# A change to a kernel

A Trainium2 kernel in raw Bass. Each change is traced through the code before it is run; then its result is given, and at the end why.

## The inputs

From the reference program:

~~~python
kernel_name = 'mk_early_fusion_embed_d1_tok_img1024_r4_a88a71'
~~~

The reference program's inputs, by name, type and shape:

~~~text
x: float32 [8, 64, 256, 4]
x_txt: int32 [8, 128]
L0_tok_Wq_w: float32 [64, 64]
L0_tok_Wq_b: float32 [64]
L0_tok_Wk_w: float32 [64, 64]
L0_tok_Wk_b: float32 [64]
L0_tok_Wv_w: float32 [64, 64]
L0_tok_Wv_b: float32 [64]
L0_tok_w_bias: float32 [256, 256]
L0_tok_out_w: float32 [256, 256]
L0_tok_out_b: float32 [256]
L0_tok_ln_g: float32 [256]
L0_tok_ln_b: float32 [256]
L0_tok_local_mask: bool [256, 256]
L0_txt_W_E: float32 [50257, 256]
L0_attn_Wq: float32 [256, 256]
L0_attn_bq: float32 [256]
L0_attn_Wk: float32 [256, 256]
L0_attn_bk: float32 [256]
L0_attn_Wv: float32 [256, 256]
L0_attn_bv: float32 [256]
L0_attn_Wo: float32 [256, 256]
L0_attn_bo: float32 [256]
L0_attn_emb_rel_k: float32 [1, 9, 16]
L0_attn_emb_rel_v: float32 [1, 9, 16]
L0_ffn_Wg: float32 [8, 256, 256]
L0_ffn_Wu: float32 [8, 256, 256]
L0_ffn_Wd: float32 [8, 256, 256]
L0_ffn_Wr: float32 [256, 8]
L0_ffn_temperature: float32 [1]
~~~

## The kernel

This version passes the check below. Parts that the changes do not touch are left out, as marked.

~~~python
from contextlib import ExitStack
import numpy as np
import concourse.bass as bass
from concourse import mybir
F32 = mybir.dt.float32
F32R = mybir.dt.float32r
BF16 = mybir.dt.bfloat16
I32 = mybir.dt.int32
U8 = mybir.dt.uint8
ALU = mybir.AluOpType
ACT = mybir.ActivationFunctionType
AX = mybir.AxisListType.X
P = 128
NB = 8
F, L, H = 64, 256, 4
E = H * F
KT = E // P
TXT = 128
T = L + TXT
TT = T // P
IT = L // P
AH, AD = 16, 16
WIN = 4
NJ = 2 * WIN + 1
NE = 8
FI = 256
FT = FI // P
SLOTS = 6
KST = SLOTS * AD
Q_PART = [0, 0, 1, 0, 2, 1]
K_PART = [0, 1, 0, 2, 0, 1]
BL = 64
WD_ = BL + 2 * WIN
ROW = WD_ * AH
BT = 64
WB = BT + 2 * WIN
ROWB = WB * AH
RJ = NJ * AH
BPITCH = BL * ROW + BL * AH
LEAD = 8192
BAND = LEAD + (T // BL) * BPITCH + 8192
PAD = WIN
TP = T + 2 * PAD
GRP = 4
PTS = 6
VC = AD + 1
EPS = 1e-5
ITEMS = AH * TT // 2
WINS = P // BL
N_LOADS = (9, 4, 13 + P // AD + NJ)
N_ZERO = 7
N_CONSTS = 8
FILL_MIX = [("residual", 0), ("mix_in", 0), ("turn_x2", 0), ("mix_sums", 0), ("router", 1),
            ("mix_out", 0), ("router_zone", 1), ("mix_norm", 1), ("router_rank", 2),
            ("norm_stats", 2), ("router_pick", 1), ("turn_norm", 2), ("project_qk", 0),
            ("project_rel", 1), ("project_v", 12)]
FILL_MAXIMA = [1, 1, 0, 0, 2, 0, 1, 1, 0, 2, 0, 0, 2, 0, 0, 2, 1, 0, 1, 1, 0, 2, 1, 0]
FILL_NEGATE = 3
FILL_OUT = [("turn_outputs", 3), ("turn_weights", 2), ("rel_values", 2), ("turn_attn", 3)]
R_DIST = 4
ZONE_LO = float(np.float32(0.5 - np.log(4.0 / 3.0)))
ZONE_HI = 0.5
CENTER = float(np.float32(1.0 / np.e))
class Signal:
    def __init__(self, sem, n, unit=1, first=0):
        self.sem, self.n, self.unit, self.first = sem, n, unit, first
    def at(self, b, k):
        return b * (self.n * self.unit) + k * self.unit + self.first
def fusion_block(nc, a, out):
    ctx = ExitStack()
    def sb(name, shape, dt=F32):
        return ctx.enter_context(nc.sbuf_tensor(name, shape, dt))
    def ps(name, shape, dt=F32):
        return ctx.enter_context(nc.psum_tensor(name, shape, dt))
    def sem(name):
        return ctx.enter_context(nc.semaphore(name))
    def sig(name, n, unit=1, first=0):
        return Signal(sem(name), n, unit, first)
    with ctx:
        ident = sb("ident", [P, P])
        ident_b = sb("ident_b", [P, P], BF16)
        head_of_row = sb("head_of_row", [P, KT, AH])
        head_of_rel = sb("head_of_rel", [P, AH])
        earlier = sb("earlier", [P, NE, NE])
        wkv = sb("wkv", [F + 1, 2 * F])
        wq_t = sb("wq_t", [F + 1, F])
# ... lines 87 to 115 left out
        q_st = sb("q_st", [KST + 2, AH, T], BF16)
        k_st = sb("k_st", [KST + 2, AH, T], BF16)
        v_one = sb("v_one", [P, TT, AH, VC])
        bands = sb("bands", [P, TT, WD_, AH])
        maxima_sb = sb("maxima", [P, TT, AH])
        neg_max = sb("neg_max", [AH // 2, 2, T], BF16)
# ... lines 122 to 136 left out
        ZF = 8192
        Z = sb("scratch", [P, ZF])
        def zone(start, *dims, rows=P):
            n = int(np.prod(dims))
            v = Z[0:rows, start:start + n]
            names = "abcd"[:len(dims)]
            if len(dims) > 1:
                v = v.rearrange(f"p ({' '.join(names)}) -> p {' '.join(names)}",
                                **{c: d for c, d in zip(names[1:], dims[1:])})
            return v
# ... lines 147 to 169 left out
        BAND_AT = ZF - TT * ROWB // 2
        band_t = Z[:, BAND_AT:ZF].bitcast(BF16).rearrange("p (i w h) -> p i w h", i=TT, h=AH)
        S = ps("S", [P, 8, 512])
        O, G, U = S[:, 3], S[:, 6], S[:, 7]
        D = S[:, 4:6]
        REL_TILES = ((0, S[:, 0, 0:E]), (1, S[:, 2, 0:E]), (2, O[:, 0:E]))
        d_parts = nc.dram_tensor("d_parts", [6, E, T], BF16, kind="Internal").ap()
        d_neg = nc.dram_tensor("d_neg", [2, 2, AH // 2, T], BF16, kind="Internal").ap()
        d_band_t = nc.dram_tensor("d_band_t", [T * ROWB], BF16, kind="Internal").ap()
        d_band_s = nc.dram_tensor("d_band_s", [BAND], F32, kind="Internal").ap()
        d_band_w = nc.dram_tensor("d_band_w", [BAND], F32, kind="Internal").ap()
        def dram(t, offset, *dims):
            return bass.AP(tensor=t.tensor, offset=offset, ap=[list(d) for d in dims])
        loaded = [sem(f"loaded{g}") for g in range(3)]
        gu_loaded = [sem(f"gu_loaded{n}") for n in range(4)]
        wd_loaded, zeroed = sem("wd_loaded"), sem("zeroed")
        zero_ready, ones_ready, psum_clear = sem("zero_ready"), sem("ones_ready"), sem("psum_clear")
        mask_float, wb_masked, ew_exp = sem("mask_float"), sem("wb_masked"), sem("ew_exp")
# ... lines 188 to 191 left out
        idx_loaded = sig("idx_loaded", 1, 16)
        txt_loaded = sig("txt_loaded", 1, 16)
        mix_pe = sig("mix_pe", 7)
        mix_act = sig("mix_act", 3)
        mix_dve = sig("mix_dve", 11)
        hid_ready = sig("hid_ready", 5)
        mix_root, ln2_root, ln3_root = sig("mix_root", 2), sig("ln2_root", 2), sig("ln3_root", 2)
        ln2 = sig("ln2", 3 * TT)
        xt_pe, xt_act = sig("xt_pe", 2), sig("xt_act", 2)
        proj_pe = sig("proj_pe", 10)
        proj_act = sig("proj_act", 10)
        v_done = sig("v_done", TT)
        split = sig("split", 6)
        q_out, k_out = sig("q_out", 3, 16), sig("k_out", 3, 16)
        stacked = sig("stacked", 2 * SLOTS, 16)
        rel_t_out, rel_s_out = sig("rel_t_out", P // BT, 16), sig("rel_s_out", TT, 16)
        band_t_in, band_s_in = sig("band_t_in", 1, 16), sig("band_s_in", WINS, 16)
        max_pe = sig("max_pe", ITEMS)
        max_done = sig("max_done", ITEMS)
        neg_pe, neg_act, neg_dve = sig("neg_pe", 2), sig("neg_act", 2), sig("neg_dve", 2)
        neg_out, neg_in = sig("neg_out", 2, 16), [sig(f"neg_in{half}", 1, 16) for half in range(2)]
        sc_pe = sig("sc_pe", ITEMS)
        sc_add = sig("sc_add", WINS * ITEMS)
        exp_done = sig("exp_done", ITEMS)
        win_done = sig("win_done", WINS * AH // 2)
        pv_done = sig("pv_done", AH // GRP)
        o_copied = sig("o_copied", AH // GRP)
        win_out = sig("win_out", WINS, 16)
        relw_in = sig("relw_in", 3, 16)
        rw_pe, rw_act = sig("rw_pe", 2), sig("rw_act", 2)
        ot_pe = sig("ot_pe", TT)
        or_pe = sig("or_pe", TT)
        att_dve = sig("att_dve", 3 * TT + 1)
        at_pe, at_act = sig("at_pe", 2), sig("at_act", 2)
        wo_pe = sig("wo_pe", TT)
        hid_bo = sig("hid_bo", 1)
        res_ready = sig("res_ready", TT)
        ln3 = sig("ln3", 3 * TT)
        x2_pe, x2_hi_done, x2_lo_done = sig("x2_pe", 2), sig("x2_hi_done", 2), sig("x2_lo_done", 2)
        r_pe = sig("r_pe", 1)
        r_act = sig("r_act", 3)
        R_STEPS = 24
        r_dve = sig("r_dve", R_STEPS)
        gate_pe, up_pe = sig("gate_pe", NE * FT), sig("up_pe", NE * FT)
        silu_done = sig("silu_done", NE * FT)
        h_done = sig("h_done", NE * FT)
        down_pe = sig("down_pe", 2 * NE)
        acc_done = sig("acc_done", NE * TT, first=1)
        stored = sig("stored", 1, 16, first=16)
        units = [("gate", 0), ("up", 0), ("gate", 1), ("up", 1)]
        for e in range(NE):
            if e + 1 < NE:
                units += [("gate", 2 * e + 2), ("up", 2 * e + 2)]
            units += [("down", e, 0), ("down", e, 1)]
            if e + 1 < NE:
                units += [("gate", 2 * e + 3), ("up", 2 * e + 3)]
        after = {"up": "hidden", "down": "accumulate"}
        def tiles_of(n):
            h = 2 * (n // 3)
            return (((h, 0), (h, 1)), ((h, 2), (h + 1, 2)), ((h + 1, 0), (h + 1, 1)))[n % 3]
        def schedule(attention, ffn):
# ... lines 253 to 256 left out
            def flush():
                while late:
                    steps.append(late.pop(0))
            def fill(n):
                for _ in range(min(n, len(left))):
                    unit = left.pop(0)
                    flush()
                    if owed and unit[0] == "down" and unit[2]:
                        steps.append(owed.pop())
                    steps.append(unit)
                    if unit[0] in after:
                        late.append((after[unit[0]],) + unit[1:])
                        seen[unit[0]] += 1
# ... lines 270 to 284 left out
            for n in range(ITEMS):
                steps.append(("maxima", n))
                fill(FILL_MAXIMA[n])
                if n == ITEMS // 2 + 1:
                    flush()
# ... lines 290 to 295 left out
            owed[:] = [("negated", 1)]
            fill(FILL_NEGATE)
            flush()
            for n in range(ITEMS):
# ... lines 300 to 306 left out
            steps += [("values", last, i, dict(seen)) for i in range(TT)] + [("copy", last)]
            for name, n in FILL_OUT:
                steps.append((name,))
                fill(n)
# ... lines 311 to 318 left out
        LATE_STEPS = ("residual", "turn_x2", "router", "router_zone", "router_rank", "router_pick",
                      "gate", "up", "down", "hidden", "accumulate", "store")
        def rounds(engine, parts):
            def do(step, b, f):
                part = parts.get(step[0])
                if part is not None:
                    part(f if step[0] in LATE_STEPS else b, *step[1:])
            for s in schedule(True, False):
                do(s, 0, None)
            with engine.Fori(1, NB) as b:
                for s in schedule(True, True):
                    do(s, b, b - 1)
            for s in schedule(False, True):
                do(s, None, NB - 1)
        def acc_of(parts):
            return TT * (parts // 2) + 2 * (parts % 2)
        def expert_half(n):
            return slice(n % 2 * NE // 2, (n % 2 + 1) * NE // 2)
        def later(b):
            return not isinstance(b, int)
        block = ctx.enter_context(nc.Block())
        @block.sync
        def _(sp):
# ... lines 342 to 368 left out
                (neg_temp[:], a["L0_ffn_temperature"].partition_broadcast(P)),
            ]]
            emb_v = a["L0_attn_emb_rel_v"]
            for r in range(P // AD):
                groups[2].append((emb_k_rows[AD * r:AD * (r + 1)],
                                  a["L0_attn_emb_rel_k"].rearrange("o j d -> d (o j)")))
            for j in range(NJ):
                rows = slice(AH * j, AH * (j + 1)) if j < P // AH else slice(0, AH)
                at = emb_v_rows0 if j < P // AH else emb_v_rows1
                groups[2].append((at[rows], dram(emb_v, j * AD, (0, AH), (1, AD))))
            def load(g):
                assert len(groups[g]) == N_LOADS[g]
                with nc.allow_non_contiguous_dma(reason="small bias and embedding columns, once"):
                    for dst, src in groups[g]:
                        sp.dma_start(dst, src).then_inc(loaded[g], 16)
            load(0)
            def mix_in(b):
                if later(b):
                    sp.wait_ge(mix_pe.sem, mix_pe.at(b - 1, 7))
                    sp.wait_ge(txt_loaded.sem, txt_loaded.at(b - 1, 1))
                sp.dma_start(x_in[0:F, :, :], a["x"][b]).then_inc(x_loaded.sem, 16)
                sp.dma_start(txt_idx[:], a["txt_t"][b]).then_inc(idx_loaded.sem, 16)
                if not later(b):
                    load(1)
                    load(2)
                    sp.wait_ge(zero_ready, 1)
                    zero = bands[:].rearrange("p i w h -> p (i w h)")
                    n = T * ROWB // P
                    sp.dma_start(dram(d_band_t, 0, (n, P), (1, n)), zero.bitcast(BF16)[:, 0:n]
                                 ).then_inc(zeroed, 16)
                    n = TT * ROW
                    for d in (d_band_s, d_band_w):
                        for r0 in range(0, BAND, P * n):
                            rows = min(P, (BAND - r0) // n)
                            rest = min(BAND - r0 - rows * n, n) if rows < P else 0
                            sp.dma_start(dram(d, r0, (n, rows), (1, n)), zero[0:rows]).then_inc(zeroed, 16)
                            if rest:
                                sp.dma_start(dram(d, r0 + rows * n, (rest, 1), (1, rest)),
                                             zero[0:1, 0:rest]).then_inc(zeroed, 16)
            def load_experts(n, name, done):
                sp.dma_start(w_d[:, expert_half(n)], a[name][expert_half(n)].rearrange(
                    "e (k p) n -> p e k n", p=P)).then_inc(done, 16)
            def prepare(b):
                for n in range(2):
                    load_experts(n, "L0_ffn_Wg", gu_loaded[n])
            def weights(b):
                for n in range(4):
                    sp.wait_ge(gu_low, n + 1)
                    if n < 2:
                        load_experts(n, "L0_ffn_Wu", gu_loaded[2 + n])
                    else:
                        load_experts(n, "L0_ffn_Wd", wd_loaded)
            def project_rel(b):
                if not later(b):
                    sp.wait_ge(zeroed, N_ZERO * 16)
                def part_out(n, done, k, out):
                    sp.wait_ge(done.sem, done.at(b, k))
                    sp.dma_start(d_parts[n].rearrange("(m p) t -> p m t", p=P), parts[n]
                                 ).then_inc(out.sem, 16)
                def stack(st, base, order):
                    for n in range(SLOTS):
                        sp.dma_start(
                            st[AD * n:AD * (n + 1)],
                            d_parts[base + order[n]].rearrange("(h d) t -> d h t", d=AD)
                        ).then_inc(stacked.sem, 16)
                part_out(0, proj_act, 3, q_out)
                part_out(1, split, 2, q_out)
                part_out(2, split, 3, q_out)
                part_out(3, proj_act, 6, k_out)
                sp.wait_ge(proj_act.sem, proj_act.at(b, 10))
                for c in range(P // BT):
                    sp.dma_start(
                        dram(d_band_t, c * BT * ROWB, (ROWB + AH, BT), (P * ROWB, TT), (1, RJ)),
                        rel_log_b[c * BT:(c + 1) * BT]).then_inc(rel_t_out.sem, 16)
                part_out(4, split, 5, k_out)
                part_out(5, split, 6, k_out)
                if later(b):
                    sp.wait_ge(sc_pe.sem, sc_pe.at(b - 1, ITEMS))
                sp.wait_ge(q_out.sem, q_out.at(b, 3))
                stack(q_st, 0, Q_PART)
                sp.wait_ge(rel_t_out.sem, rel_t_out.at(b, P // BT))
                sp.dma_start(band_t.rearrange("p i w h -> p i (w h)"),
                             dram(d_band_t, 0, (ROWB, P), (P * ROWB, TT), (1, ROWB))
                             ).then_inc(band_t_in.sem, 16)
                sp.wait_ge(k_out.sem, k_out.at(b, 3))
                stack(k_st, 3, K_PART)
                for i in range(TT):
                    sp.dma_start(
                        dram(d_band_s, LEAD + (i * P) * (ROW + AH) - WIN * ROW + WIN * AH,
                             (ROW + AH, P), (ROW, NJ), (1, AH)),
                        rel_log[:, i].rearrange("p (j h) -> p j h", j=NJ)).then_inc(rel_s_out.sem, 16)
                sp.wait_ge(rel_s_out.sem, rel_s_out.at(b, TT))
                if later(b):
                    sp.wait_ge(win_out.sem, win_out.at(b - 1, WINS))
                for c in range(P // BL):
                    sp.dma_start(
                        bands[c * BL:(c + 1) * BL].rearrange("p i w h -> p i (w h)"),
                        dram(d_band_s, LEAD + c * BPITCH, (ROW, BL), (P // BL * BPITCH, TT), (1, ROW))
                    ).then_inc(band_s_in.sem, 16)
            def negate(b, half, seen):
                sp.wait_ge(neg_act.sem, neg_act.at(b, half + 1))
                sp.wait_ge(neg_dve.sem, neg_dve.at(b, half + 1))
                sp.dma_start(d_neg[half].rearrange("i h t -> h i t"), neg_max[:]
                             ).then_inc(neg_out.sem, 16)
                sp.wait_ge(neg_out.sem, neg_out.at(b, half + 1))
                sp.dma_start(q_st[KST:KST + 2, half * AH // 2:(half + 1) * AH // 2], d_neg[half]
                             ).then_inc(neg_in[half].sem, 16)
            def windows_back(b):
                sp.wait_ge(win_done.sem, win_done.at(b, WINS * AH // 2))
                for c in range(P // BL):
                    sp.dma_start(
                        dram(d_band_w, LEAD + c * BPITCH, (ROW, BL), (P // BL * BPITCH, TT), (1, ROW)),
                        bands[c * BL:(c + 1) * BL].rearrange("p i w h -> p i (w h)")
                    ).then_inc(win_out.sem, 16)
                sp.wait_ge(win_out.sem, win_out.at(b, WINS))
                sp.wait_ge(pv_done.sem, pv_done.at(b, AH // GRP))
                for i in range(TT):
                    sp.dma_start(
                        rel_w[:, i].rearrange("p (j h) -> p j h", j=NJ),
                        dram(d_band_w, LEAD + (i * P) * (ROW + AH) - WIN * ROW + WIN * AH,
                             (ROW + AH, P), (ROW, NJ), (1, AH))).then_inc(relw_in.sem, 16)
            def store(f):
                sp.wait_ge(acc_done.sem, acc_done.at(f, NE * TT))
                sp.dma_start(out[f].rearrange("(i p) e -> p i e", p=P), out_st).then_inc(stored.sem, 16)
            rounds(sp, {"mix_in": mix_in, "prepare": prepare, "project_rel": project_rel,
                        "weights": weights, "negate": negate, "turn_weights": windows_back,
                        "store": store})
            sp.wait_ge(stored.sem, stored.at(NB - 1, 1))
        @block.tensor
        def _(pe):
            def turn(dst, src, rows=P):
                return pe.transpose(dst, src, ident[0:rows, 0:rows])
            pe.wait_ge(loaded[0], 16 * N_LOADS[0])
            pe.wait_ge(ew_exp, 1)
            for si in range(IT):
                for ti in range(IT):
                    last = turn(S[:, si, ti * P:(ti + 1) * P],
                                Z[:, 1024 + ti * L + si * P:1024 + ti * L + (si + 1) * P])
                last.then_inc(ew_turned, 1)
            def mix_in(b):
                if not later(b):
                    pe.wait_ge(ones_ready, 1)
# ... lines 511 to 550 left out
            def turned(src, ready, steps, done, b, bank=0):
                pe.wait_ge(ready.sem, ready.at(b, steps))
                for k in range(KT):
                    for i in range(TT):
                        last = turn(S[:, bank + k, i * P:(i + 1) * P], src[:, i, k * P:(k + 1) * P])
                    last.then_inc(done.sem, 1)
            def turn_norm(b):
                turned(xn, ln2, 3 * TT, xt_pe, b)
            banks = [S[:, 2], S[:, 0], S[:, 1], O]
            def project_qk(b):
                if not later(b):
                    pe.wait_ge(loaded[2], 16 * N_LOADS[2])
                    pe.wait_ge(consts, N_CONSTS)
                pe.wait_ge(xt_act.sem, xt_act.at(b, 2))
                for n, (w, m) in enumerate([(w_q, 0), (w_q, 1), (w_k, 0), (w_k, 1)]):
                    for k in range(KT):
                        mm = pe.matmul(banks[n][:, 0:T], w[:, k, m * P:(m + 1) * P], xn_t[:, k, :],
                                       start=(k == 0), stop=(k == KT - 1))
                    mm.then_inc(proj_pe.sem, 1)
            def project_rel(b):
                for i, copied in enumerate((2, 2, 4)):
                    pe.wait_ge(proj_act.sem, proj_act.at(b, copied))
                    for m in range(KT):
                        mm = pe.matmul(banks[i][:, 0:RJ], qf[:, m, i * P:(i + 1) * P],
                                       rel_k[:, m].rearrange("p j h -> p (j h)"),
                                       start=(m == 0), stop=(m == KT - 1))
                    mm.then_inc(proj_pe.sem, 1)
            def project_v(b):
                for i in range(TT):
                    pe.wait_ge(proj_act.sem, proj_act.at(b, (5, 7, 8)[i]))
                    for k in range(KT):
                        mm = pe.matmul(banks[(3 + i) % 4][:, 0:E], xn_t[:, k, i * P:(i + 1) * P],
                                       w_v[:, k, :], start=(k == 0), stop=(k == KT - 1))
                    mm.then_inc(proj_pe.sem, 1)
            def maxima(b, n):
                if n == 0:
# ... lines 587 to 592 left out
                for l, (h, i) in enumerate(tiles_of(n)):
                    bank = 2 * (n % 2) + l
                    pe.matmul(S[:, bank, PAD:PAD + T], q_st[0:KST, h, i * P:(i + 1) * P],
                              k_st[0:KST, h, :], start=True, stop=False, skip_group_check=True)
                    for c in range(P // BT):
                        rows = slice(c * BT, (c + 1) * BT)
                        first, last = i * P + c * BT == 0, i * P + (c + 1) * BT == T
                        w0, w1 = (WIN if first else 0), (WB - WIN if last else WB)
                        at = PAD + i * P + c * BT - WIN
                        mm = pe.matmul(S[rows, bank, at + w0:at + w1], ident_b[rows, rows],
                                       band_t[rows, i, w0:w1, h],
                                       start=False, stop=True, skip_group_check=True)
                mm.then_inc(max_pe.sem, 1)
            def weights_ready(b):
                pe.wait_ge(wd_loaded, 2 * 16)
                pe.wait_ge(gu_high, 4)
                pe.wait_ge(gu_low, 4)
            def negate(b, half, seen):
                pe.wait_ge(max_done.sem, max_done.at(b, (half + 1) * ITEMS // 2))
                if seen["down"]:
                    pe.wait_ge(acc_done.sem, acc_done.at(b - 1, acc_of(seen["down"])))
                if half:
                    pe.wait_ge(neg_dve.sem, neg_dve.at(b, half))
                for i in range(TT):
                    last = turn(S[0:AH // 2, 5, i * P:(i + 1) * P],
                                maxima_sb[:, i, half * AH // 2:(half + 1) * AH // 2])
                last.then_inc(neg_pe.sem, 1)
            def negated(b, half):
                pe.wait_ge(neg_dve.sem, neg_dve.at(b, half + 1))
            def attend(b, n, seen):
# ... lines 623 to 633 left out
                for l, (h, i) in enumerate(tiles_of(n)):
                    mm = pe.matmul(S[:, 2 * (n % 3) + l, PAD:PAD + T], k_st[:, h, i * P:(i + 1) * P],
                                   q_st[:, h, :], start=True, stop=True)
                mm.then_inc(sc_pe.sem, 1)
            def values(b, g, i, seen):
# ... lines 639 to 649 left out
                if i == TT - 1:
                    mm.then_inc(pv_done.sem, 1)
            def turn_outputs(b):
                pe.wait_ge(o_copied.sem, o_copied.at(b, AH // GRP))
                for i in range(TT):
                    for g in range(AH // GRP):
                        last = turn(S[:, i, g * P:(g + 1) * P], o_sb[:, g, i * P:(i + 1) * P])
                    last.then_inc(ot_pe.sem, 1)
            def turn_weights(b):
                pe.wait_ge(att_dve.sem, att_dve.at(b, 2 * TT + 1))
                for i in range(TT):
                    last = turn(O[:, i * P:(i + 1) * P], rel_w[:, i, 0:P])
                last.then_inc(rw_pe.sem, 1)
                for i in range(TT):
                    last = turn(S[0:RJ - P, 1, i * P:(i + 1) * P], rel_w[:, i, P:RJ])
                last.then_inc(rw_pe.sem, 1)
            def rel_values(b):
                pe.wait_ge(rw_act.sem, rw_act.at(b, 2))
                for i, dst in REL_TILES:
                    pe.matmul(dst, rwt0[:, i * P:(i + 1) * P], rel_v0[:].rearrange("p h d -> p (h d)"),
                              start=True, stop=False)
                    pe.matmul(dst, rwt1[:, i * P:(i + 1) * P], rel_v1[:].rearrange("p h d -> p (h d)"),
                              start=False, stop=True).then_inc(or_pe.sem, 1)
            def turn_attn(b):
                turned(attn, att_dve, 3 * TT + 1, at_pe, b)
            def residual(b):
                pe.wait_ge(at_act.sem, at_act.at(b, 2))
                pe.wait_ge(acc_done.sem, acc_done.at(b - 1, NE * TT))
                for i in range(TT):
                    dst = D[:, i // 2, (i % 2) * E:(i % 2 + 1) * E]
                    for k in range(KT):
                        mm = pe.matmul(dst, attn_t[:, k, i * P:(i + 1) * P], w_o[:, k, :],
                                       start=(k == 0), stop=(k == KT - 1))
                    mm.then_inc(wo_pe.sem, 1)
            def turn_x2(b):
                turned(xn2, ln3, 3 * TT, x2_pe, b, 6)
# ... lines 686 to 697 left out
            def hidden_tile(f, n, dst, hi, lo, done, free):
                e, m = n // FT, n % FT
                if n:
                    pe.wait_ge(free.sem, free.at(f, n))
                j = 0
                for ws, xs in ((hi, x2_hi), (hi, x2_lo), (lo, x2_hi)):
                    for k in range(KT):
                        mm = pe.matmul(dst[:, 0:T], ws[:, e, k, m * P:(m + 1) * P], xs[:, k, :],
                                       start=(j == 0), stop=(j == 3 * KT - 1))
                        j += 1
                mm.then_inc(done.sem, 1)
            def gate(f, n):
                hidden_tile(f, n, G, wg_hi, wg_lo, gate_pe, silu_done)
            def up(f, n):
                hidden_tile(f, n, U, wu_hi, wu_lo, up_pe, h_done)
# ... lines 713 to 725 left out
            rounds(pe, {"mix_in": mix_in, "mix_sums": mix_sums, "mix_out": mix_out,
                        "turn_norm": turn_norm, "project_qk": project_qk, "project_rel": project_rel,
                        "project_v": project_v, "maxima": maxima, "weights_ready": weights_ready, "negate": negate,
                        "negated": negated, "attend": attend, "values": values, "turn_weights": turn_weights,
                        "turn_outputs": turn_outputs, "rel_values": rel_values, "turn_attn": turn_attn,
                        "residual": residual, "turn_x2": turn_x2, "router": router, "gate": gate,
                        "up": up, "down": down})
        @block.scalar
        def _(act):
# ... lines 735 to 738 left out
            def mix_in(b):
                for i in range(IT):
                    act.wait_ge(mix_pe.sem, mix_pe.at(b, i + 1))
                    nc.scalar.activation(ek[:, i].rearrange("p (h d) -> p h d", h=H),
                                         S[:, i].rearrange("p (h c) -> p h c", h=H)[:, :, 0:F],
                                         ACT.Exp).then_inc(mix_act.sem, 1)
                act.wait_ge(mix_pe.sem, mix_pe.at(b, 3))
                nc.scalar.activation(eq, S[:, 2].rearrange("p (m t) -> p m t", m=KT), ACT.Exp,
                                     scale=-1.0).then_inc(mix_act.sem, 1)
            def prepare(b):
                act.wait_ge(loaded[2], 16 * N_LOADS[2])
                nc.scalar.activation(bq4[:], bq4[:], ACT.Copy, scale=AD ** -0.5).then_inc(consts, 1)
                nc.scalar.activation(wr_hi[:], w_r[:], ACT.Copy).then_inc(wr_high, 1)
            def turn_norm(b):
                if not later(b):
                    act.wait_ge(consts, N_CONSTS)
                for k in range(KT):
                    act.wait_ge(xt_pe.sem, xt_pe.at(b, k + 1))
                    nc.scalar.activation(xn_t[:, k], S[:, k, 0:T], ACT.Copy).then_inc(xt_act.sem, 1)
            banks = [S[:, 2], S[:, 0], S[:, 1], O]
            def project_qk(b):
                for n in range(4):
                    act.wait_ge(proj_pe.sem, proj_pe.at(b, n + 1))
                    dst, bias, scale = (qf, bq4, AD ** -0.5) if n < 2 else (kf, bk1, 1.0)
                    nc.scalar.activation(dst[:, n % 2], banks[n][:, 0:T], ACT.Identity,
                                         bias=bias[:, n % 2:n % 2 + 1], scale=scale
                                         ).then_inc(proj_act.sem, 1)
                    if n % 2:
                        act.wait_ge(proj_act.sem, proj_act.at(b, (2, 5)[n // 2]))
                        nc.scalar.activation(parts[n // 2 * 3], (qf, kf)[n // 2], ACT.Copy
                                             ).then_inc(proj_act.sem, 1)
            def project_rel(b):
                for i in range(TT):
                    act.wait_ge(proj_pe.sem, proj_pe.at(b, 5 + i))
                    nc.scalar.activation(rel_log[:, i], banks[i][:, 0:RJ], ACT.Copy
                                         ).then_inc(proj_act.sem, 1)
                act.wait_ge(proj_act.sem, proj_act.at(b, 9))
                nc.scalar.activation(rel_log_b, rel_log, ACT.Copy).then_inc(proj_act.sem, 1)
            def weights(b):
                for n in range(4):
                    hi = (wg_hi, wu_hi)[n // 2]
                    act.wait_ge(gu_loaded[n], 16)
                    nc.scalar.activation(hi[:, expert_half(n)], w_d[:, expert_half(n)],
                                         ACT.Copy).then_inc(gu_high, 1)
            def negate(b, half, seen):
                act.wait_ge(neg_pe.sem, neg_pe.at(b, half + 1))
                if half:
                    act.wait_ge(neg_out.sem, neg_out.at(b, 1))
                elif later(b):
                    act.wait_ge(neg_out.sem, neg_out.at(b - 1, 2))
                nc.scalar.activation(neg_max[:, 0], S[0:AH // 2, 5, 0:T], ACT.Copy, scale=-1.0
                                     ).then_inc(neg_act.sem, 1)
            def attend(b, n, seen):
                act.wait_ge(sc_add.sem, sc_add.at(b, WINS * (n + 1)))
                (h, i), (h2, _) = tiles_of(n)
                if h >= PTS and n % 3 == 0:
                    act.wait_ge(pv_done.sem, pv_done.at(b, (h - PTS) // GRP + 1))
                    act.wait_ge(win_done.sem, win_done.at(b, WINS * ((h - PTS) // 2 + 1)))
                s0 = h % PTS
                dst = p_t[:, s0:s0 + 2, i, :] if h2 > h else p_t[:, s0, 0:2, :]
                c0 = 2 * (n % 3)
                nc.scalar.activation(dst, S[:, c0:c0 + 2, PAD:PAD + T], ACT.Exp).then_inc(exp_done.sem, 1)
            def copy(b, g):
                act.wait_ge(pv_done.sem, pv_done.at(b, g + 1))
                nc.scalar.activation(o_sb[:, g], S[:, 6 + g % 2, 0:T], ACT.Copy).then_inc(o_copied.sem, 1)
            def turn_weights(b):
                act.wait_ge(rw_pe.sem, rw_pe.at(b, 1))
                nc.scalar.activation(rwt0, O[:, 0:T], ACT.Copy).then_inc(rw_act.sem, 1)
                act.wait_ge(rw_pe.sem, rw_pe.at(b, 2))
                nc.scalar.activation(rwt1, S[0:RJ - P, 1, 0:T], ACT.Copy).then_inc(rw_act.sem, 1)
            def turn_attn(b):
                for k in range(KT):
                    act.wait_ge(at_pe.sem, at_pe.at(b, k + 1))
                    nc.scalar.activation(attn_t[:, k], S[:, k, 0:T], ACT.Copy).then_inc(at_act.sem, 1)
            def turn_x2(b):
                for k in range(KT):
                    act.wait_ge(x2_pe.sem, x2_pe.at(b, k + 1))
                    nc.scalar.activation(x2_hi[:, k], S[:, 6 + k, 0:T], ACT.Copy).then_inc(x2_hi_done.sem, 1)
            def router(b):
                act.wait_ge(r_pe.sem, r_pe.at(b, 1))
                act.wait_ge(stored.sem, stored.at(b - 1, 1))
                nc.scalar.activation(rt[0], S[:, 5, 0:TT * NE].rearrange("p (i e) -> p i e", i=TT),
                                     ACT.Exp, scale=neg_temp[:]).then_inc(r_act.sem, 1)
                act.wait_ge(r_dve.sem, r_dve.at(b, R_DIST))
                nc.scalar.activation(rt[4], rt[3], ACT.Exp, scale=-1.0 / 0.1).then_inc(r_act.sem, 1)
                nc.scalar.activation(rt[5], rt[3], ACT.Exp, scale=-1.0 / 0.3).then_inc(r_act.sem, 1)
            def gate(f, n):
                act.wait_ge(gate_pe.sem, gate_pe.at(f, n + 1))
                if n:
                    act.wait_ge(h_done.sem, h_done.at(f, n))
                nc.scalar.activation(silu[:], G[:, 0:T], ACT.Silu).then_inc(silu_done.sem, 1)
            rounds(act, {"mix_in": mix_in, "prepare": prepare, "turn_norm": turn_norm,
                         "project_qk": project_qk, "project_rel": project_rel, "weights": weights,
                         "negate": negate, "attend": attend, "copy": copy, "turn_weights": turn_weights,
                         "turn_attn": turn_attn, "turn_x2": turn_x2, "router": router, "gate": gate})
        @block.vector
        def _(dve):
            dve.memset(bands[:], 0.0).then_inc(zero_ready, 1)
            dve.memset(x_in[F:F + 1], 1.0).then_inc(ones_ready, 1)
            dve.memset(spare[:, 2:3], 0.0).then_inc(stored.sem, 16)
# ... lines 839 to 849 left out
            def stats(b, sg, k, src, tiles):
                for i in range(tiles):
                    dve.bn_stats(stat[:, i], src(i)).then_inc(sg.sem, 1)
                dve.wait_ge(sg.sem, sg.at(b, k + tiles))
                dve.memset(spare[:, 0:1], 0.0)
                for i in range(tiles):
                    dve.bn_aggr(mv[:, i], stat[:, i]).then_inc(sg.sem, 1)
            def norm(b, sg, rooted, src, dst, tiles):
                dve.wait_ge(rooted.sem, rooted.at(b, 2))
                for i in range(tiles):
                    dve.tensor_scalar(dst(i), src(i), mv[:, i, 0:1], rstd[:, i:i + 1], ALU.subtract,
                                      ALU.mult).then_inc(sg.sem, 1)
            def mix_in(b):
                for i in range(IT):
                    dve.wait_ge(mix_act.sem, mix_act.at(b, i + 1))
                    dve.tensor_tensor(ekv[:, i].rearrange("p (h d) -> p h d", h=H),
                                      ek[:, i].rearrange("p (h d) -> p h d", h=H),
                                      S[:, i].rearrange("p (h c) -> p h c", h=H)[:, :, F:2 * F],
                                      ALU.mult).then_inc(mix_dve.sem, 1)
            def mix_sums(b):
                dve.wait_ge(mix_act.sem, mix_act.at(b, 3))
                dve.wait_ge(mix_pe.sem, mix_pe.at(b, 4))
                dve.scalar_tensor_tensor(dd.rearrange("p m t -> p (m t)"), eq.rearrange("p m t -> p (m t)"),
                                         1.0, O[:, 0:KT * L], ALU.add, ALU.mult).then_inc(mix_dve.sem, 1)
                dve.wait_ge(mix_dve.sem, mix_dve.at(b, 3))
                dve.reciprocal(dd, dd).then_inc(mix_dve.sem, 1)
                dve.wait_ge(mix_pe.sem, mix_pe.at(b, 5))
                dve.wait_ge(mix_dve.sem, mix_dve.at(b, 4))
                dve.tensor_tensor(y_t.rearrange("p m t -> p (m t)"), S[:, 0, 0:KT * L],
                                  dd.rearrange("p m t -> p (m t)"), ALU.mult).then_inc(mix_dve.sem, 1)
            def mixed(i):
                return S[:, 1, i * E:(i + 1) * E]
            def mix_out(b):
                dve.wait_ge(mix_pe.sem, mix_pe.at(b, 7))
                stats(b, mix_dve, 5, mixed, IT)
            def mix_norm(b):
                norm(b, mix_dve, mix_root, mixed, lambda i: hid[:, i], IT)
# ... lines 887 to 903 left out
            def norm_stats(b):
                dve.wait_ge(hid_ready.sem, hid_ready.at(b, 5))
                stats(b, ln2, 0, lambda i: hid[:, i], TT)
            def turn_norm(b):
                norm(b, ln2, ln2_root, lambda i: hid[:, i], lambda i: xn[:, i], TT)
            banks = [O, S[:, 2], S[:, 0]]
            def project_qk(b):
                for n, (src, p3) in enumerate(((qf, parts[0:3]), (kf, parts[3:6]))):
                    k = 3 * n
                    dve.wait_ge(proj_act.sem, proj_act.at(b, (3, 6)[n]))
                    if n:
                        dve.wait_ge(split.sem, split.at(b, k))
                    dve.tensor_tensor(rest, src, p3[0], ALU.subtract).then_inc(split.sem, 1)
                    dve.wait_ge(split.sem, split.at(b, k + 1))
                    dve.tensor_copy(p3[1], rest).then_inc(split.sem, 1)
                    dve.wait_ge(split.sem, split.at(b, k + 2))
                    dve.tensor_tensor(p3[2], rest, p3[1], ALU.subtract).then_inc(split.sem, 1)
            def project_v(b):
                for i in range(TT):
                    dve.wait_ge(proj_pe.sem, proj_pe.at(b, 8 + i))
                    dve.tensor_tensor(v_one[:, i, :, 0:AD],
                                      banks[i][:, 0:E].rearrange("p (h d) -> p h d", h=AH),
                                      bv_all[:].rearrange("p (h d) -> p h d", h=AH), ALU.add
                                      ).then_inc(v_done.sem, 1)
            def maxima(b, n):
                dve.wait_ge(max_pe.sem, max_pe.at(b, n + 1))
                (h, i), (h2, _) = tiles_of(n)
                dst = maxima_sb[:, i, h:h + 2] if h2 > h else maxima_sb[:, 0:2, h]
                c0 = 2 * (n % 2)
                dve.tensor_reduce(dst, S[:, c0:c0 + 2, PAD:PAD + T], AX, ALU.max).then_inc(max_done.sem, 1)
            def negate(b, half, seen):
                dve.wait_ge(neg_act.sem, neg_act.at(b, half + 1))
                dve.scalar_tensor_tensor(neg_max[:, 1], S[0:AH // 2, 5, 0:T], -1.0, neg_max[:, 0],
                                         ALU.mult, ALU.subtract).then_inc(neg_dve.sem, 1)
            def attend(b, n, seen):
                if n == 0:
                    dve.wait_ge(band_s_in.sem, band_s_in.at(b, WINS))
                dve.wait_ge(sc_pe.sem, sc_pe.at(b, n + 1))
                (h, i), (h2, _) = tiles_of(n)
                for c in range(P // BL):
                    rows = slice(c * BL, (c + 1) * BL)
                    at = 2 * (n % 3) * 512 + PAD + i * P + c * BL - WIN
                    win = bass.AP(tensor=S, offset=S[rows].offset + at,
                                  ap=[[S[rows].ap[0][0], BL], [512 if h2 > h else 512 + P, 2], [1, WD_]])
                    band = (bands[rows, i, :, h:h + 2].rearrange("p w h -> p h w") if h2 > h
                            else bands[rows, 0:2, :, h])
                    dve.tensor_tensor(win, win, band, ALU.add).then_inc(sc_add.sem, 1)
            def turn_outputs(b):
                dve.wait_ge(win_done.sem, win_done.at(b, WINS * 6))
                for i in range(TT):
                    dve.wait_ge(ot_pe.sem, ot_pe.at(b, i + 1))
                    heads = S[:, i].rearrange("p (h d) -> p h d", h=AH)
                    dve.reciprocal(rden[:, i], heads[:, :, AD]).then_inc(att_dve.sem, 1)
                    dve.wait_ge(att_dve.sem, att_dve.at(b, 2 * i + 1))
                    dve.tensor_tensor(attn[:, i].rearrange("p (h d) -> p h d", h=AH), heads[:, :, 0:AD],
                                      rden[:, i].unsqueeze(2).broadcast_to([P, AH, AD]), ALU.mult
                                      ).then_inc(att_dve.sem, 1)
            def turn_weights(b):
                dve.wait_ge(relw_in.sem, relw_in.at(b, TT))
                by_j = rel_w.rearrange("p i (j h) -> p i j h", j=NJ)
                dve.tensor_tensor(by_j, by_j, rden.unsqueeze(2).broadcast_to([P, TT, NJ, AH]), ALU.mult
                                  ).then_inc(att_dve.sem, 1)
            def rel_values(b):
                for n, (i, rel) in enumerate(REL_TILES):
                    dve.wait_ge(or_pe.sem, or_pe.at(b, n + 1))
                    dve.tensor_tensor(attn[:, i], attn[:, i], rel, ALU.add).then_inc(att_dve.sem, 1)
            def residual(b):
                dve.wait_ge(hid_bo.sem, hid_bo.at(b, 1))
                for i in range(TT):
                    dve.wait_ge(wo_pe.sem, wo_pe.at(b, max(i + 1, 2)))
                    src = D[:, i // 2, (i % 2) * E:(i % 2 + 1) * E]
                    dve.tensor_tensor(res[:, i], src, hid[:, i], ALU.add).then_inc(res_ready.sem, 1)
                dve.wait_ge(res_ready.sem, res_ready.at(b, TT))
                stats(b, ln3, 0, lambda i: res[:, i], TT)
            def turn_x2(b):
                norm(b, ln3, ln3_root, lambda i: res[:, i], lambda i: xn2[:, i], TT)
                for k in range(KT):
                    dve.wait_ge(x2_hi_done.sem, x2_hi_done.at(b, k + 1))
                    dve.tensor_tensor(x2_lo[:, k], S[:, 6 + k, 0:T], x2_hi[:, k].bitcast(F32), ALU.subtract
                                      ).then_inc(x2_lo_done.sem, 1)
            def stepper(b, k):
                def step(ins):
                    k[0] += 1
                    ins.then_inc(r_dve.sem, 1)
                    dve.wait_ge(r_dve.sem, r_dve.at(b, k[0]))
                return step
            ex, inh, zone_, dist, w, fb, rank, fbw = rt[0:8]
            def router(b):
                k = [0]
                step = stepper(b, k)
                dve.wait_ge(r_act.sem, r_act.at(b, 1))
                step(dve.tensor_scalar(inh, ex, 1.0, None, ALU.add))
                step(dve.reciprocal(inh, inh))
                step(dve.tensor_scalar(dist, inh, CENTER, None, ALU.subtract))
                step(dve.scalar_tensor_tensor(dist, dist, -1.0, dist, ALU.mult, ALU.max))
                assert k[0] == R_DIST
                step(dve.tensor_scalar(zone_, inh, ZONE_HI, None, ALU.is_le))
                step(dve.scalar_tensor_tensor(zone_, inh, ZONE_LO, zone_, ALU.is_ge, ALU.mult))
            def each(x):
                return x.unsqueeze(2).broadcast_to([P, TT, NE])
            def router_zone(b):
                step = stepper(b, [R_DIST + 2])
                dve.wait_ge(r_act.sem, r_act.at(b, 3))
                step(dve.tensor_tensor(w, w, zone_, ALU.mult))
                step(dve.tensor_reduce(rsum, w, AX, ALU.add))
                step(dve.tensor_scalar(rsum, rsum, 1e-8, None, ALU.is_lt))
            def router_rank(b):
                step = stepper(b, [R_DIST + 5])
                other = fb.unsqueeze(2).broadcast_to([P, TT, NE, NE])
                own = fb.unsqueeze(3).broadcast_to([P, TT, NE, NE])
                low = earlier[:].unsqueeze(1).broadcast_to([P, TT, NE, NE])
                step(dve.tensor_tensor(rpair, other, own, ALU.is_equal))
                step(dve.tensor_tensor(rpair, rpair, low, ALU.mult))
                step(dve.tensor_tensor(rpair2, other, own, ALU.is_gt))
                step(dve.tensor_tensor(rpair, rpair, rpair2, ALU.add))
                step(dve.tensor_reduce(rank, rpair, AX, ALU.add))
# ... lines 1020 to 1034 left out
            def hidden(f, n):
                dve.wait_ge(silu_done.sem, silu_done.at(f, n + 1))
                dve.wait_ge(up_pe.sem, up_pe.at(f, n + 1))
                if n >= 3:
                    dve.wait_ge(down_pe.sem, down_pe.at(f, 2 * ((n - 3) // FT + 1)))
                dve.tensor_tensor(hT[:, n % 3], silu[:], U[:, 0:T], ALU.mult).then_inc(h_done.sem, 1)
            def accumulate(f, e, part):
# ... lines 1042 to 1045 left out
                if last and part == 0 and not isinstance(f, int):
                    dve.wait_ge(win_done.sem, win_done.at(f + 1, WINS * 6))
                    dve.wait_ge(pv_done.sem, pv_done.at(f + 1, AH // GRP))
                for i in ((0, 1), (2,))[part]:
# ... lines 1050 to 1061 left out
        def _(pool):
# ... lines 1063 to 1066 left out
            pool.wait_ge(pool_consts, 5)
            nc.gpsimd.memset(k_st[KST:KST + 2], 1.0).then_inc(pool_consts, 1)
            pool.wait_ge(pool_consts, 6)
            def root(b, stats, steps, done, tiles):
                pool.wait_ge(stats.sem, stats.at(b, steps))
                nc.gpsimd.tensor_tensor(rstd[:, 0:tiles], mv[:, 0:tiles, 1], eps[:].broadcast_to([P, tiles]),
                                        ALU.add).then_inc(done.sem, 1)
                pool.wait_ge(done.sem, done.at(b, 1))
                nc.gpsimd.tensor_tensor(rstd[:, 0:tiles], rstd[:, 0:tiles],
                                        neg_half[:].broadcast_to([P, tiles]), ALU.pow
                                        ).then_inc(done.sem, 1)
            def mix_in(b):
                pool.wait_ge(idx_loaded.sem, idx_loaded.at(b, 1))
                if later(b):
                    pool.wait_ge(hid_ready.sem, hid_ready.at(b - 1, 5))
                nc.gpsimd.tensor_tensor(spare[:, 1:2], one[:], one[:], ALU.mult)
                pool.indirect_dma_start(txt_row[:], None, a["L0_txt_W_E"],
                                        bass.IndirectOffsetOnAxis(ap=txt_idx[:, 0:1], axis=0)
                                        ).then_inc(txt_loaded.sem, 16)
            def mix_sums(b):
                pool.wait_ge(txt_loaded.sem, txt_loaded.at(b, 1))
                if later(b):
                    pool.wait_ge(res_ready.sem, res_ready.at(b - 1, TT))
                nc.gpsimd.tensor_tensor(hid[:, IT], txt_row[:], root_e[:].broadcast_to([P, E]), ALU.mult
                                        ).then_inc(hid_ready.sem, 1)
            def mix_out(b):
                root(b, mix_dve, 5 + 2 * IT, mix_root, IT)
            def mix_norm(b):
                if not later(b):
                    pool.wait_ge(loaded[1], 16 * N_LOADS[1])
                for i in range(IT):
                    pool.wait_ge(mix_dve.sem, mix_dve.at(b, 5 + 2 * IT + 1 + i))
                    nc.gpsimd.tensor_tensor(hid[:, i], hid[:, i], ln_g[:], ALU.mult).then_inc(hid_ready.sem, 1)
                    pool.wait_ge(hid_ready.sem, hid_ready.at(b, 2 + 2 * i))
                    nc.gpsimd.tensor_tensor(hid[:, i], hid[:, i], ln_b[:], ALU.add).then_inc(hid_ready.sem, 1)
            def norm_stats(b):
                root(b, ln2, 2 * TT, ln2_root, TT)
            def project_rel(b):
                if not later(b):
                    pool.wait_ge(loaded[2], 16 * N_LOADS[2])
                pool.wait_ge(ln2.sem, ln2.at(b, 3 * TT))
                nc.gpsimd.tensor_tensor(hid[:], hid[:], bo_all[:].unsqueeze(1).broadcast_to([P, TT, E]),
                                        ALU.add).then_inc(hid_bo.sem, 1)
            def weights(b):
                for n in range(4):
                    hi, lo = ((wg_hi, wg_lo), (wu_hi, wu_lo))[n // 2]
                    half = expert_half(n)
                    pool.wait_ge(gu_high, n + 1)
                    nc.gpsimd.tensor_tensor(lo[:, half], w_d[:, half],
                                            hi[:, half].bitcast(F32), ALU.subtract).then_inc(gu_low, 1)
                pool.wait_ge(gu_low, 4)
            def attend(b, n, seen):
# ... lines 1119 to 1127 left out
                for c in range(P // BL):
                    rows = slice(c * BL, (c + 1) * BL)
                    if c or pair:
                        pool.wait_ge(win_done.sem, win_done.at(b, WINS * pair + c))
                    else:
                        pool.wait_ge(hid_bo.sem, hid_bo.at(b, 1))
# ... lines 1134 to 1140 left out
            def residual(b):
                root(b, ln3, 2 * TT, ln3_root, TT)
# ... lines 1143 to 1145 left out
_NAMES = ["x", "L0_tok_w_bias", "L0_tok_Wk_b", "L0_tok_Wv_b", "L0_tok_Wq_b", "L0_tok_out_w", "L0_tok_out_b",
# ... lines 1147 to 1149 left out
def kernel(**inputs):
# ... lines 1151 to 1160 left out
    data["head_of_row"] = (row[:, None, None] // AD + (P // AD) * np.arange(KT)[None, :, None]
                           == np.arange(AH)[None, None, :]).astype(np.float32)
# ... lines 1163 to 1167 left out
    for name, array in data.items():
        arrays[f"in_{name}"] = array
        aps[name] = nc.dram_tensor(f"in_{name}", array.shape, mybir.dt.from_np(array.dtype),
                                   kind="ExternalInput").ap()
    out = nc.dram_tensor("out_0", (NB, T, E), F32, kind="ExternalOutput").ap()
# ... lines 1173 to 1175 left out
~~~

## The check

Each version is built for the chip and then run in the instruction-level simulator with its race detector on. The run must end, and the outputs must be finite and agree with the reference within bounds. A version can fail by a data race, a semaphore race, a deadlock, NaN or inf, wrong values, a read of memory that it has not written, or a refusal by the build. The simulator fills memory that was never written with NaN and refuses most reads of bytes that still belong to an earlier tile.

## Change 1, to the kernel above

~~~diff
--- before.py
+++ after.py
@@ -30,9 +30,10 @@
 Q_PART = [0, 0, 1, 0, 2, 1]
 K_PART = [0, 1, 0, 2, 0, 1]
 BL = 64
+BS = 32
 WD_ = BL + 2 * WIN
 ROW = WD_ * AH
-BT = 64
+BT = P
 WB = BT + 2 * WIN
 ROWB = WB * AH
 RJ = NJ * AH
@@ -53,10 +54,10 @@
 FILL_MIX = [("residual", 0), ("mix_in", 0), ("turn_x2", 0), ("mix_sums", 0), ("router", 1),
             ("mix_out", 0), ("router_zone", 1), ("mix_norm", 1), ("router_rank", 2),
             ("norm_stats", 2), ("router_pick", 1), ("turn_norm", 2), ("project_qk", 0),
-            ("project_rel", 1), ("project_v", 12)]
-FILL_MAXIMA = [1, 1, 0, 0, 2, 0, 1, 1, 0, 2, 0, 0, 2, 0, 0, 2, 1, 0, 1, 1, 0, 2, 1, 0]
-FILL_NEGATE = 3
-FILL_OUT = [("turn_outputs", 3), ("turn_weights", 2), ("rel_values", 2), ("turn_attn", 3)]
+            ("project_rel", 1), ("project_v", 20)]
+FILL_MAXIMA = [0, 0, 0, 1, 0, 0, 0, 1, 0, 0, 0, 1, 0, 0, 0, 1, 0, 0, 0, 1, 0, 0, 0, 0]
+FILL_NEGATE = 2
+FILL_OUT = [("turn_outputs", 6), ("turn_weights", 2), ("rel_values", 2), ("turn_attn", 0)]
 R_DIST = 4
 ZONE_LO = float(np.float32(0.5 - np.log(4.0 / 3.0)))
 ZONE_HI = 0.5
@@ -216,7 +217,7 @@
         win_done = sig("win_done", WINS * AH // 2)
         pv_done = sig("pv_done", AH // GRP)
         o_copied = sig("o_copied", AH // GRP)
-        win_out = sig("win_out", WINS, 16)
+        win_out = sig("win_out", P // BS, 16)
         relw_in = sig("relw_in", 3, 16)
         rw_pe, rw_act = sig("rw_pe", 2), sig("rw_act", 2)
         ot_pe = sig("ot_pe", TT)
@@ -393,9 +394,11 @@
                     load(2)
                     sp.wait_ge(zero_ready, 1)
                     zero = bands[:].rearrange("p i w h -> p (i w h)")
-                    n = T * ROWB // P
-                    sp.dma_start(dram(d_band_t, 0, (n, P), (1, n)), zero.bitcast(BF16)[:, 0:n]
-                                 ).then_inc(zeroed, 16)
+                    n, most = T * ROWB // P, 2 * TT * ROW
+                    for at in range(0, n, most):
+                        some = min(most, n - at)
+                        sp.dma_start(dram(d_band_t, at, (n, P), (1, some)), zero.bitcast(BF16)[:, 0:some]
+                                     ).then_inc(zeroed, 16)
                     n = TT * ROW
                     for d in (d_band_s, d_band_w):
                         for r0 in range(0, BAND, P * n):
@@ -446,12 +449,13 @@
                     sp.wait_ge(sc_pe.sem, sc_pe.at(b - 1, ITEMS))
                 sp.wait_ge(q_out.sem, q_out.at(b, 3))
                 stack(q_st, 0, Q_PART)
+                sp.wait_ge(k_out.sem, k_out.at(b, 3))
+                stack(k_st, 3, K_PART)
+                sp.wait_ge(proj_pe.sem, proj_pe.at(b, 10))
                 sp.wait_ge(rel_t_out.sem, rel_t_out.at(b, P // BT))
                 sp.dma_start(band_t.rearrange("p i w h -> p i (w h)"),
                              dram(d_band_t, 0, (ROWB, P), (P * ROWB, TT), (1, ROWB))
                              ).then_inc(band_t_in.sem, 16)
-                sp.wait_ge(k_out.sem, k_out.at(b, 3))
-                stack(k_st, 3, K_PART)
                 for i in range(TT):
                     sp.dma_start(
                         dram(d_band_s, LEAD + (i * P) * (ROW + AH) - WIN * ROW + WIN * AH,
@@ -459,7 +463,7 @@
                         rel_log[:, i].rearrange("p (j h) -> p j h", j=NJ)).then_inc(rel_s_out.sem, 16)
                 sp.wait_ge(rel_s_out.sem, rel_s_out.at(b, TT))
                 if later(b):
-                    sp.wait_ge(win_out.sem, win_out.at(b - 1, WINS))
+                    sp.wait_ge(win_out.sem, win_out.at(b - 1, P // BS))
                 for c in range(P // BL):
                     sp.dma_start(
                         bands[c * BL:(c + 1) * BL].rearrange("p i w h -> p i (w h)"),
@@ -475,12 +479,14 @@
                              ).then_inc(neg_in[half].sem, 16)
             def windows_back(b):
                 sp.wait_ge(win_done.sem, win_done.at(b, WINS * AH // 2))
-                for c in range(P // BL):
+                for c in range(P // BS):
+                    w0 = c * BS % BL
                     sp.dma_start(
-                        dram(d_band_w, LEAD + c * BPITCH, (ROW, BL), (P // BL * BPITCH, TT), (1, ROW)),
-                        bands[c * BL:(c + 1) * BL].rearrange("p i w h -> p i (w h)")
+                        dram(d_band_w, LEAD + c * BS // BL * BPITCH + w0 * (ROW + AH), (ROW, BS),
+                             (P // BL * BPITCH, TT), (1, (BS + 2 * WIN) * AH)),
+                        bands[c * BS:(c + 1) * BS, :, w0:w0 + BS + 2 * WIN].rearrange("p i w h -> p i (w h)")
                     ).then_inc(win_out.sem, 16)
-                sp.wait_ge(win_out.sem, win_out.at(b, WINS))
+                sp.wait_ge(win_out.sem, win_out.at(b, P // BS))
                 sp.wait_ge(pv_done.sem, pv_done.at(b, AH // GRP))
                 for i in range(TT):
                     sp.dma_start(
~~~

### Trace

1. Hunks in order.
   - (a) Constants: new `BS = 32`; `BT = P` makes `WB` 136 and `ROWB` 2176.
   - (b) Fill counts: `project_v` 20, new `FILL_MAXIMA`, `FILL_NEGATE = 2`, new `FILL_OUT`.
   - (c) `win_out` counts `P // BS` = 4.
   - (d) Zeroing of `d_band_t` is cut into pieces of at most `most` elements.
   - (e) In SP `project_rel`, the k stack moves ahead of the `band_t` load, and a wait on `proj_pe` 10 is added.
   - (f) The wait on the previous `win_out` uses 4.
   - (g) `windows_back` stores 32-row pieces with 40 columns, then waits for 4.

2. Zeroing and its count. `n = 384*2176//128` = 6528 and `most = 2*3*1152` = 6912, so `range(0, 6528, 6912)` gives one trip with `some` = 6528. The source `zero.bitcast(BF16)` has 6912 elements per partition, enough. The target spans 128*6528 = 835584 = `T * ROWB`, the whole tensor. For the other two: BPITCH = 74752 and BAND = 464896. The first trip takes 128 rows of 3456 (442368), and the second takes 6 rows with a rest of 1792, so 3 DMAs each. The total is 1 + 6 = 7 = `N_ZERO`.

3. Writing `d_band_t`. `range(P // BT)` has one trip, and `rel_t_out` has n = 1, so `at(b, 1)` = 16(b+1), matching. Row p of tile i lands at i*278528 + p*2192, that is row p, column w = p..p+8. The largest index is 557056 + 278384 + 143 = 835583, inside. Each image writes the same places, so the zeros around them stay. The load then reads (2176, 128), (278528, 3), (1, 2176), matching `band_t` at 3*136*16 bf16.

4. `maxima` on PE. The single c has rows 0:128.
   - i=0: w0=4, w1=136, at=0, columns 4..136.
   - i=1: at=128, columns 128..264.
   - i=2: at=256, w1=132, columns 256..388.

   Column PAD+key with key = 128i + w - 4 agrees with w = p + j. All lie inside 4..388, which the first matmul (`start=True`) wrote, so the `start=False` add accumulates on set bits. The operands are `ident_b` 128x128 and 136 bf16 columns: legal, and the output stays in one bank. The start waits of this function are partly left out.

5. Scratch placement. `BAND_AT = 8192 - 3264` = 4928, where it was 6464, so columns 4928..6463 are newly covered. Which projection buffers lie there? The zone table is left out. Test the candidates by what orders the DMA:
   - `xn_t`: its last readers are the `project_v` matmuls. `mm.then_inc(proj_pe.sem, 1)` reaches 4+3+3 = 10, and SP now waits for exactly that. PE matmuls complete in program order, as the Trainium skill's tensor engine page says, so earlier reads are done too.
   - `qf`: read by `project_rel` matmuls (below 10), by ACT's parts copy and by DVE's split, which q_out and k_out imply.
   - `kf`, `rest`, `parts`: `k_out.at(b, 3)` follows split 6 and the part stores, and `q_out` covers the first three.
   - `rel_log_b`: `rel_t_out` is waited before the load.
   - `rel_log`: it is read by the `rel_s_out` DMAs issued after the load. It would be hurt only if placed at or above 4928, and the printed lines do not place it. No verdict can rest on that.

   The added wait shows that exactly one buffer, read until proj_pe 10, came under the band.

6. Does the new SP wait close a cycle? PE `project_v` needs `proj_act` 5, 7, 8, which ACT gives from `proj_pe` 1..7. None of these needs SP's later DMAs. The preceding FFN units wait for DVE and ACT steps earlier in the same step list. SP's stores of the previous output also come earlier. No cycle.

7. The moved k stack. Overwriting `k_st` needs the last image's `attend` reads done: `sc_pe.at(b - 1, ITEMS)` is still ahead of both stacks. The total on `stacked` stays 12 DMAs; only their place relative to `band_t_in`, a separate semaphore, changes.

8. `windows_back`, by hand.
   - c=0: w0=0, offset LEAD, rows 0..31, columns 0..39.
   - c=1: w0=32, 32//64=0, offset LEAD+32*(1152+16), rows 32..63, columns 32..71.
   - c=2: block 1, w0=0.
   - c=3: 96//64=1, w0=32.

   An element of local row r, column w belongs at block + r*ROW + w*AH; for r=w=32 that is 32*ROW+32*AH, equal to the offset. Each run is 40*16 = 640, and the sliced (w h) stays contiguous. Source and target are both [32, 3, 640].

9. Does the read-back need a column not stored any more? For query g and offset j it reads k*ROW + (g+4)*AH with k = g+j-4, so w = r + (g-k) + 4, between r and r+8. Row 31 needs up to 39, stored. Row 32 needs from 32, stored. At g=380, k=384 the address is LEAD+448512, just past the blocks and zeroed. At k=-1, g=3 it is LEAD-1152+112, zeroed lead. The dropped columns are never read.

10. `win_out`: four increments of 16 per image against `at(b, 4)` = 64(b+1), both in `windows_back` and the next image's `project_rel`. No printed wait uses the old `WINS` for it. `band_s_in` keeps WINS = 2 with two DMAs.

11. Fill schedule. There are 4 + 7*6 + 2 = 48 units. The new counts: mix 11+20 = 31, maxima 5, negate 2, out 10, total 48, so turn_attn with 0 leaves none behind on the printed calls. Part of `schedule` is left out. Units 31..35 are down(4,1), gate 11, up 11, gate 12, up 12; the negate fill is down(5,0), down(5,1).

12. Bank 5 and `negate`: could a down overwrite the transposes? Between the halves no down is issued. Half 1 waits `neg_dve.at(b, half)` for half 0's readers. In the negate fill, `owed.pop()` places `("negated", 1)` before down(5,1), the part in bank 5; down(5,0) writes bank 4. The flush afterwards issues the last accumulate, that of down(5,1), so the later `seen` waits can be met.

13. The out phase: turn_outputs takes gate/up 13, gate/up 14 and down 6. Banks 6 and 7 are free by `o_copied.at(b, AH // GRP)`, and banks 4, 5 by ACT's exps, earlier in its FIFO than the last copy. turn_weights takes gate/up 15 beside banks 3 and 1. rel_values takes down 7, in banks 4, 5 beside 0, 2, 3. `fill` flushes hidden 15 before down(7,0) is issued. The last accumulate waits for `win_done` and `pv_done` of f+1, earlier work. `residual` still waits `acc_done` 24 before reusing D. `rwt0`/`rwt1` over x2 operands would matter, but x2 stays live through all of attention, and its placement is not printed.

14. Weighing: counts, addresses, banks and waits all agree. The riskiest new access is the wider `band_t` DMA into columns 4928..6463, closed for the projection operands by `sp.wait_ge(proj_pe.sem, proj_pe.at(b, 10))` with the k_out and rel_t_out waits. The residual doubt is the unprinted zone placement, chiefly `rel_log`. The forecast is a pass.

Verdict before the run: it passes the check (chance of passing: 79 in 100).

### Result

The version passed the check. It also gave the right result on a Trainium2 chip.

## Why change 1 passed

A near version deadlocked:

~~~text
DeadlockException: Deadlock detected!
simulate(): machine quiescent with 22 timeline(s) still parked — deadlock:
  core 0 I-108: parked on SemWait { wait: SyncWait { sync_type: semaphore, id: 108, ant_name: Some("zeroed"), wait_mode: sem_ge_imm, wait_value: Some(128), wait_reg: None }, receive_overhead_ns: 0 }
  core 0 I-1972: parked on SemWait { wait: SyncWait { sync_type: semaphore, id: 105, ant_name: Some("gu_loaded2"), wait_mode: sem_ge_imm, wait_value: Some(16), wait_reg: None }, receive_overhead_ns: 8 }
[cut]
~~~

From that version to this one:

~~~diff
--- before.py
+++ after.py
@@ -50,5 +50,5 @@
 WINS = P // BL
 N_LOADS = (9, 4, 13 + P // AD + NJ)
-N_ZERO = 8
+N_ZERO = 7
 N_CONSTS = 8
 FILL_MIX = [("residual", 0), ("mix_in", 0), ("turn_x2", 0), ("mix_sums", 0), ("router", 1),
~~~

The count of zeroing DMAs is where this could most easily have broken. The zeroing of `d_band_t` is now a loop. With `ROWB` = 136*16 = 2176, `n` = 384*2176/128 = 6528 and `most` = 2*3*1152 = 6912, so `range(0, n, most)` makes one trip. `d_band_s` and `d_band_w` take three DMAs each: 128 rows, 6 rows, and a rest of 1792 elements. That is 1 + 6 = 7 increments of 16, or 112. `N_ZERO = 7` makes `sp.wait_ge(zeroed, N_ZERO * 16)` wait for exactly 112.

The near version differs only in `N_ZERO = 8`. Its wait becomes 128, and the message shows it: instruction I-108 parked on `zeroed` with `wait_value: Some(128)`. No further DMA increments `zeroed`, so SP stops there in the first image. SP also issues the `Wu` loads on `gu_loaded[2 + n]`, which is why I-1972 is parked on `gu_loaded2`; the remaining parked timelines are cut, and likely follow from the same stop. The rule is plain semaphore arithmetic from the code: a `wait_ge` above the total ever added never passes.

The trace in hindsight. The forecast was right. Step 2 decided it: 6528 against 6912, one trip, three DMAs for each of the two other tensors, seven in all. Recounted, these numbers hold: `WB` 136, 835584 elements, `BAND_AT` 4928, the last target element 835583, runs of 640, 48 units filled as 31 + 5 + 2 + 10.

Two claims are false. Step 5 says the added wait "shows that exactly one buffer" came under the band; a wait on `proj_pe` 10 shows no placement and no number of buffers. Step 6 says that `proj_act` 5, 7 and 8 come from `proj_pe` 1..7; ACT's `project_rel` gives 7 after `proj_pe` 5 and 8 after `proj_pe` 6, so the range is 1..6, and the finding of no cycle stands.

Steps 5 and 13 rested on left-out zone placement, step 11 on a partly left-out `schedule`. The pass settles the doubts about `rel_log` and the fills for the simulator, and the chip's right result agrees.

To carry over. When a change turns a one-off DMA into a loop of pieces that share a semaphore, compute the trip count from the new shapes and compare the total of increments with the constant in the wait.
